# A change to a kernel

A Trainium2 kernel in raw Bass. Each change is traced through the code before it is run; then its result is given, and at the end why.

## The inputs

From the reference program:

~~~python
kernel_name = 'mk_decoder_postln_d1_seqx_r8_951b7f'
~~~

The reference program's inputs, by name, type and shape:

~~~text
x: float32 [32, 64, 256]
ctx_512: float32 [32, 64, 64]
L0_attn_Wq: float32 [256, 256]
L0_attn_Wk: float32 [256, 256]
L0_attn_Wv: float32 [256, 256]
L0_attn_Wg: float32 [256, 256]
L0_attn_Wp: float32 [256, 256]
L0_xattn_Wq: float32 [2048, 256]
L0_xattn_w_kc_q: float32 [16, 128, 192]
L0_xattn_w_kc_kv: float32 [16, 128, 64]
L0_xattn_W_qr: float32 [16, 192, 64]
L0_xattn_W_kr: float32 [16, 64, 64]
L0_xattn_Wo: float32 [256, 2048]
L0_ffn_gate_weight: float32 [32, 256]
L0_ffn_gate_up_proj: float32 [32, 192, 256]
L0_ffn_down_proj: float32 [32, 256, 96]
L0_ffn_layer_alpha: float32 []
~~~

## The kernel

This version passes the check below. Parts that the changes do not touch are left out, as marked.

~~~python
from contextlib import ExitStack
import numpy as np
import concourse.bass as bass
from concourse import mybir
F32 = mybir.dt.float32
F32R = mybir.dt.float32r
I32 = mybir.dt.int32
ALU = mybir.AluOpType
ACT = mybir.ActivationFunctionType
AX = mybir.AxisListType.X
P = 128
D = 256
KC = D // P
SEQ = 64
TOKENS = 32 * SEQ
TILES = 4
BT = TILES * P
BLOCKS = TOKENS // BT
SEQS = BT // SEQ
PAIRS = 8
DC = 64
DQ = 192
HALF = DQ // 2
EXPERTS = 32
INTER = 96
TOPK = 8
TAU = 0.05
GROUP = 4
ROWS = GROUP * INTER // P
SHARE = INTER // ROWS
GROUPS = EXPERTS // GROUP
GW = GROUP * INTER
LN_EPS = 1e-5
RMS_EPS = float(np.finfo(np.float32).eps)
RSQRT_SEED = 1597463007.0
def build(nc, a, out, c_dram):
    ctx = ExitStack()
    sb = lambda stack, name, shape, dt=F32: stack.enter_context(nc.sbuf_tensor(name, shape, dt))
    sem = lambda name: ctx.enter_context(nc.semaphore(name))
# ... lines 40 to 70 left out
    alpha = sb(att, "alpha", [P, 1])
    small = sb(att, "small", [P, 160])
    stats = sb(att, "stats", [P, TILES, 6])
    rt = sb(att, "rt", [P, 4, TILES, EXPERTS])
    top = sb(att, "top", [P, TILES, TOPK])
    rs = sb(att, "rs", [P, 8, TILES])
    ss = small[:, 0:4]
    nt = small[:, 12:24].rearrange("p (k t) -> p k t", t=4)
    mv = small[:, 4:12].rearrange("p (t c) -> p t c", c=2)
    mx = small[:, 24:56].rearrange("p (k h) -> p k h", h=16)
    sm = small[:, 56:88].rearrange("p (k h) -> p k h", h=16)
    neg = small[:, 88:89]
    qT, kT, gT = qkgv[:, 0:2], qkgv[:, 2:4], qkgv[:, 4:6]
    v = qkgv[:, 6:8].rearrange("p a (t d) -> p (a t) d", d=D)
    e = prod[:, 0:4, :].rearrange("p (k a) n -> p k (a n)", k=2)
    flat = roped[:, :, :, :].rearrange("p a b n -> p (a b n)")
    at = flat[:, 0:2048].rearrange("p (k r s) -> p k r s", k=2, s=P)
    ct = flat[:, 2048:3072].rearrange("p (r s) -> p r s", s=P)
    raw_wq = lq[:, :, :].rearrange("p r n -> p (r n)").rearrange("p (h c) -> p h c", h=16)
    raw_kcq = flat.rearrange("p (h q) -> p h q", h=16)
    x2f = x2T_all[:, :, :].rearrange("p c n -> p (c n)")
    l_qr = x2f[:, 0:3072].rearrange("p (r t n) -> p r t n", r=PAIRS, t=3)
    r_kr = x2f[:, 3072:4096].rearrange("p (r n) -> p r n", r=PAIRS)
    raw_wo = x2f.rearrange("p (h n) -> p h n", h=16)
    raw_kv = prod[:, 0:2, :].rearrange("p a n -> p (a n)").rearrange("p (h d) -> p h d", h=16)
    raw_w = [prod[:, i, :].rearrange("p (c n) -> p c n", n=D) for i in range(2, 6)]
    att.close()
    ffn = ExitStack()
# ... lines 99 to 109 left out
    h_lo = sb(ffn, "h_lo", [P, 3, BT], F32R)
    res = sb(ffn, "res", [P, BLOCKS, TILES, D])
    fst = sb(ffn, "fst", [P, TILES, 6])
    fsm = sb(ffn, "fsm", [P, 24])
    fscale = sb(ffn, "fscale", [P, BLOCKS, 2, TILES])
    fmv = fsm[:, 0:8].rearrange("p (t c) -> p t c", c=2)
    fnt = fsm[:, 8:20].rearrange("p (k t) -> p k t", t=4)
    ffn.close()
    acc = x2T_all
    GU = KC * 2 * GW
    def gate_up(w, kc, gu, j):
        o = (kc * 2 + gu) * GW + j * P
        return w[:, o:o + P]
    def down(w, j, m):
        o = GU + j * D + m * P
        return w[:, o:o + P]
    ps = ctx.enter_context(nc.psum_tensor("ps", [P, 8, 512], F32))
    bank = lambda i: ps[:, i, :]
    LOGITS = ps[:, 7, KC * P:KC * P + TILES * EXPERTS]
    LAST_LOGITS = ps[:, 4, 0:TILES * EXPERTS]
    s_ident, s_tables = sem("ident_loaded"), sem("tables_loaded")
    s_const, s_raw0, s_raw1, s_raw2, s_raw3 = map(sem, ("const_loaded", "raw_w_loaded", "raw_a_loaded", "raw_m_loaded", "raw_u_loaded"))
    s_whi, s_wlo = sem("w_hi_ready"), sem("w_lo_ready")
    s_zero = sem("zeros_ready")
    s_aps, s_ahi, s_alo = sem("a_in_psum"), sem("a_hi_ready"), sem("a_lo_ready")
    s_mps, s_m = sem("m_in_psum"), sem("m_ready")
    s_ups, s_u = sem("u_in_psum"), sem("u_ready")
    s_xb, s_xbfree = sem("x_loaded"), sem("x_buffer_free")
    s_kv, s_kvfree = sem("kv_loaded"), sem("kv_buffer_free")
    s_ss = sem("square_sums_ready")
    s_xn = sem("xn_ready")
# ... lines 141 to 164 left out
    s_fload = [sem("even_expert_weights_loaded"), sem("odd_expert_weights_loaded")]
    s_fhi, s_flo = sem("expert_weights_hi"), sem("expert_weights_lo")
    s_ctp, s_cT, s_cdram = sem("cT_in_psum"), sem("cT_ready"), sem("cT_stored")
    s_cb = [[sem(f"routing_rows_{w}_{n}_loaded") for n in range(BLOCKS)] for w in range(2)]
    s_yhi, s_ylo = sem("y_hi_ready"), sem("y_lo_ready")
    s_g, s_up = sem("gate_in_psum"), sem("up_in_psum")
    s_sg, s_su, s_hc = sem("silu_ready"), sem("silu_up_ready"), sem("hidden_ready")
    s_hhi, s_hlo = sem("hidden_hi_ready"), sem("hidden_lo_ready")
    s_d, s_acc = sem("down_step_done"), sem("accumulated")
    s_ft, s_scale, s_res, s_out = sem("ffn_out_in_psum"), sem("final_scale_ready"), sem("result_ready"), sem("result_stored")
    class Own:
        def __init__(self, eng, s):
            self.eng, self.s, self.n = eng, s, 0
        def step(self, ins):
            ins.then_inc(self.s, 1)
            self.n += 1
            return self.n
        def need(self, n=None):
            self.eng.wait_ge(self.s, self.n if n is None else n)
        def restart(self):
            self.need()
            self.eng.sem_clear(self.s)
            self.n = 0
    def split_matmuls(pe, dst, l_hi, l_lo, r_hi, r_lo, first, last, check=False):
        pe.matmul(dst, l_hi, r_hi, start=first, stop=False, skip_group_check=check)
        pe.matmul(dst, l_hi, r_lo, start=False, stop=False, skip_group_check=check)
        return pe.matmul(dst, l_lo, r_hi, start=False, stop=last, skip_group_check=check)
    def rsqrt(dve, own, value, y, t):
        own.need()
        own.step(dve.tensor_scalar(y.bitcast(I32), value.bitcast(I32), -0.5, RSQRT_SEED, ALU.mult, ALU.add))
        for _ in range(4):
            own.need()
            own.step(dve.tensor_tensor(t, y, y, ALU.mult))
            own.need()
            own.step(dve.scalar_tensor_tensor(out=t, in0=t, scalar=-0.5, in1=value, op0=ALU.mult, op1=ALU.mult))
            own.need()
            own.step(dve.scalar_tensor_tensor(out=y, in0=t, scalar=1.5, in1=y, op0=ALU.add, op1=ALU.mult))
    STEPS = 2 * BLOCKS * ROWS
    NB = 2 * BLOCKS
    def place(k):
        return k // (BLOCKS * ROWS) % 2, k // ROWS % BLOCKS, k % ROWS
    cols = lambda n: slice(n * BT, (n + 1) * BT)
    def over_groups(eng, body):
        body(0, True, False)
        with eng.Fori(0, GROUPS // 2 - 2) as i:
            body(i + 1, False, False)
        body(GROUPS // 2 - 1, False, True)
    C_BANKS = (6, 7, 5, 4)
    def turn_c(pe, n):
        if n == LAST:
            pe.wait_ge(s_c, BLOCKS)
        else:
            pe.wait_ge(s_kept, 32 * LAST + 1)
        for t in range(TILES):
            src = rt[:, 3, t, :] if n == LAST else c_all[:, TILES * n + t, :]
            mm = pe.transpose(ps[0:EXPERTS, C_BANKS[n], t * P:(t + 1) * P], src, ident[:])
        mm.then_inc(s_ctp, 1)
    def cT_out(act, n):
        act.wait_ge(s_q, 24 * BLOCKS)
        act.wait_ge(s_ctp, n + 1)
        act.activation(cT[0:EXPERTS, cols(n)], ps[0:EXPERTS, C_BANKS[n], :], ACT.Copy).then_inc(s_cT, 1)
    def y_hi_out(act, n):
        src = x2T[:] if n == LAST else x2T_all[:, :, cols(n)]
        if n == LAST:
            act.wait_ge(s_x2T, 4 * BLOCKS)
        else:
            act.wait_ge(s_q, 24 * BLOCKS)
            act.wait_ge(s_kept, 32 * LAST + 1)
        act.activation(y_hi[:, :, cols(n)], src, ACT.Copy).then_inc(s_yhi, 1)
    def y_lo_out(pool, n):
        src = x2T[:] if n == LAST else x2T_all[:, :, cols(n)]
        pool.wait_ge(s_yhi, n + 1)
        pool.tensor_tensor(y_lo[:, :, cols(n)], src, y_hi[:, :, cols(n)].bitcast(F32), ALU.subtract).then_inc(s_ylo, 1)
    def f_hi_out(act, w, part):
        s = slice(part * 768, (part + 1) * 768)
        act.activation(f_hi[:, w, s], f_raw[:, w, s], ACT.Copy).then_inc(s_fhi, 1)
    def f_lo_out(pool, w, g):
        pool.wait_ge(s_fhi, g * 3 + 3)
        pool.tensor_tensor(f_lo[:, w], f_raw[:, w], f_hi[:, w].bitcast(F32), ALU.subtract).then_inc(s_flo, 1)
    def h_lo_out(eng, done, k, used=True):
        eng.wait_ge(s_hhi, done + 1)
        if used:
            eng.wait_ge(s_d, done - 2)
        if eng is nc.gpsimd and k == POOL_STEP:
            eng.wait_ge(s_hlo, done)
        eng.tensor_tensor(h_lo[:, k % 3], hc[:, k % 2], h_hi[:, k % 3].bitcast(F32), ALU.subtract).then_inc(s_hlo, 1)
    TURN_C = 7
    X2_STEP, LOGITS_STEP, ROUTE_STEPS = 0, 1, (2, 4, 5)
    FINAL_BANKS = (4, 4, 0, 2)
    POOL_STEP = 17
    FINAL_STEP = 19
    def ffn_scalar(act, x2T_out):
        def body(it, first, last):
            base = it * STEPS
            def hi(k):
                act.wait_ge(s_hc, base + k + 1)
                if not first or k >= 3:
                    act.wait_ge(s_d, base + k - 2)
                act.activation(h_hi[:, k % 3], hc[:, k % 2], ACT.Copy).then_inc(s_hhi, 1)
            for k in range(STEPS):
                act.wait_ge(s_g, base + k + 1)
                if not first or k >= 2:
                    act.wait_ge(s_su, base + k - 1)
                act.activation(sg[:, k % 2], bank(2 * (k % 2)), ACT.Silu).then_inc(s_sg, 1)
                if not first or k >= 1:
                    hi(k - 1)
                if first and k == X2_STEP:
                    x2T_out(LAST, 2, 7)
                    x2T_out(LAST, 3, 5)
                if first and k == LOGITS_STEP:
                    act.wait_ge(s_lsub, BLOCKS)
                    act.activation(rt[:, 1], rt[:, 0], ACT.Exp).then_inc(s_lexp, 1)
                if first and k == 3:
                    y_hi_out(act, LAST)
                if first and k == TURN_C:
                    cT_out(act, LAST)
                if 4 <= k < 7:
                    if k == 4:
                        act.wait_ge(s_fload[1], it * 32 + 32)
                    f_hi_out(act, 1, k - 4)
                if 14 <= k < 17 and not last:
                    if k == 14:
                        act.wait_ge(s_fload[0], it * 32 + 64)
                        act.wait_ge(s_d, base + STEPS // 2)
                    f_hi_out(act, 0, k - 14)
                if last and k == FINAL_STEP + 3:
                    final_apply(0)
            if last:
                hi(STEPS - 1)
                final_apply(1)
                final_apply(2)
                final_apply(3)
        def final_apply(n):
            f = FINAL_BANKS[n]
            y = ps[:, f:f + 2, :].rearrange("p k (t d) -> p (k t) d", d=D)
            act.wait_ge(s_scale, n + 1)
            for t in range(TILES):
                act.activation(res[:, n, t], y[:, t], ACT.Identity, bias=fscale[:, n, 1, t:t + 1],
                               scale=fscale[:, n, 0, t:t + 1]).then_inc(s_res, 1)
        over_groups(act, body)
    def ffn_pool(pool):
        y_lo_out(pool, LAST)
        def body(it, first, last):
            f_lo_out(pool, 1, 2 * it + 1)
            if not last:
                f_lo_out(pool, 0, 2 * it + 2)
            else:
                for k in range(POOL_STEP, STEPS):
                    h_lo_out(pool, it * STEPS + k, k)
        over_groups(pool, body)
    def ffn_sync(sp, keep_x2):
        def load(w, g):
            sp.dma_start(f_raw[:, w, 0:GU], a["L0_ffn_gate_up_proj"][g]).then_inc(s_fload[w], 16)
            sp.dma_start(f_raw[:, w, GU:], a["L0_ffn_down_proj"][g]).then_inc(s_fload[w], 16)
        def load_c(w, g, n):
            rows = c_dram[g, :, cols(n)].unsqueeze(1).broadcast_to((GROUP, SHARE, BT))
            sp.dma_start(cb[:, w, cols(n)], rows).then_inc(s_cb[w][n], 16)
        def store_c(n):
            sp.wait_ge(s_cT, n + 1)
            sp.dma_start(c_dram.rearrange("g e t -> (g e) t")[:, cols(n)], cT[0:EXPERTS, cols(n)]).then_inc(s_cdram, 16)
            sp.wait_ge(s_cdram, 16 * n + 16)
            load_c(0, 0, n)
            load_c(1, 1, n)
# ... lines 328 to 336 left out
        with sp.Fori(0, GROUPS // 2 - 1) as it:
            for w in range(2):
                sp.wait_ge(s_flo, 2 * it + w + 1)
                load(w, 2 * it + w + 2)
            for w in range(2):
                for n in range(BLOCKS):
                    sp.wait_ge(s_hc, it * STEPS + w * (STEPS // 2) + ROWS * (n + 1))
                    load_c(w, 2 * it + w + 2, n)
        for n in range(BLOCKS):
            sp.wait_ge(s_res, TILES * (n + 1))
            sp.dma_start(out[n], res[:, n]).then_inc(s_out, 16)
        sp.wait_ge(s_out, 16 * BLOCKS)
    def ffn_vector(dve, own, shift_logits, route):
        dve.sem_inc(s_acc, 1)
        def final_norm(n, part):
            f = FINAL_BANKS[n]
            y = ps[:, f:f + 2, :].rearrange("p k (t d) -> p (k t) d", d=D)
            own.need()
            if part == 0:
                dve.wait_ge(s_ft, n + 1)
                for t in range(TILES):
                    own.step(dve.bn_stats(fst[:, t, :], y[:, t]))
            else:
                for t in range(TILES):
                    own.step(dve.bn_aggr(fmv[:, t, :], fst[:, t, :]))
                own.need()
                own.step(dve.tensor_scalar(fnt[:, 0], fmv[:, :, 1], LN_EPS, None, ALU.add))
                rsqrt(dve, own, fnt[:, 0], fscale[:, n, 0], fnt[:, 2])
                own.need()
                dve.scalar_tensor_tensor(out=fscale[:, n, 1], in0=fmv[:, :, 0], scalar=-1.0, in1=fscale[:, n, 0],
                                         op0=ALU.mult, op1=ALU.mult).then_inc(s_scale, 1)
                dve.wait_ge(s_scale, n + 1)
        def body(it, first, last):
            base = it * STEPS
            def lo(k):
                h_lo_out(dve, base + k, k, not first or k >= 3)
            def accumulate(nb):
                n = nb % BLOCKS
                if first and nb == LAST:
                    dve.wait_ge(s_kept, 32 * LAST + 17)
                dve.wait_ge(s_d, base + ROWS * (nb + 1))
                dve.wait_ge(s_acc, it * NB + nb + 1)
                dve.tensor_tensor(acc[:, :, cols(n)], acc[:, :, cols(n)], ps[:, 6:8, :], ALU.add).then_inc(s_acc, 1)
            for k in range(STEPS):
                if (k - 5) % ROWS == 0 and (not first or k >= 5):
                    accumulate((k - 5) // ROWS)
                w, n, j = place(k)
                dve.wait_ge(s_sg, base + k + 1)
                dve.wait_ge(s_up, base + k + 1)
                dve.tensor_tensor(su[:, k % 2], sg[:, k % 2], bank(2 * (k % 2) + 1), ALU.mult).then_inc(s_su, 1)
                if j == 0:
                    dve.wait_ge(s_cb[w][n], it * 16 + 16)
                if last and k >= POOL_STEP + 2:
                    dve.wait_ge(s_hlo, base + k - 1)
                dve.wait_ge(s_su, base + k + 1)
                dve.tensor_tensor(hc[:, k % 2], su[:, k % 2], cb[:, w, cols(n)], ALU.mult).then_inc(s_hc, 1)
                if (not first or k >= 1) and not (last and k > POOL_STEP):
                    lo(k - 1)
                if first and k == LOGITS_STEP:
                    shift_logits(LAST, LAST_LOGITS)
                if first and k in ROUTE_STEPS:
                    route(LAST, ROUTE_STEPS.index(k))
                if last and k in (FINAL_STEP + 1, FINAL_STEP + 2):
                    final_norm(0, k - FINAL_STEP - 1)
                if last and k == FINAL_STEP + 4:
                    final_norm(1, 0)
            if last:
                final_norm(1, 1)
                final_norm(2, 0)
                final_norm(2, 1)
                accumulate(NB - 1)
                final_norm(3, 0)
                final_norm(3, 1)
        over_groups(dve, body)
    def ffn_tensor(pe, turn_x2, logits):
        def body(it, first, last):
            base = it * STEPS
            def up(k):
                w, n, j = place(k)
                f = 2 * (k % 2)
                if k % (STEPS // 2) == 0:
                    pe.wait_ge(s_fhi, 3 * (2 * it + w) + 3)
                    pe.wait_ge(s_flo, 2 * it + w + 1)
# ... lines 420 to 423 left out
                if first and k == 1:
                    pe.wait_ge(s_at, 4 * BLOCKS)
                if not first or k >= 2:
                    pe.wait_ge(s_su, base + k - 1)
                for gu, s in ((0, s_g), (1, s_up)):
# ... lines 429 to 432 left out
            def dn(k):
                w, n, j = place(k)
                pe.wait_ge(s_hlo, base + k + 1)
                if first and k == 0:
                    pe.wait_ge(s_r2, 4 * BLOCKS)
                    pe.wait_ge(s_x2T, 4 * BLOCKS)
                if j == 0:
                    pe.wait_ge(s_acc, it * NB + k // ROWS + 1)
                for m in range(KC):
                    mm = split_matmuls(pe, bank(6 + m), down(f_hi[:, w], j, m), down(f_lo[:, w], j, m),
                                       h_hi[:, k % 3], h_lo[:, k % 3], j == 0, j == ROWS - 1)
                mm.then_inc(s_d, 1)
            def turn_out(n):
                pe.wait_ge(s_acc, GROUPS * BLOCKS - BLOCKS + n + 2)
                if n == 1:
                    pe.wait_ge(s_res, TILES)
                if n >= 2:
                    pe.wait_ge(s_su, GROUPS * BLOCKS * ROWS + n - LAST)
# ... lines 451 to 481 left out
    LAST = BLOCKS - 1
    def over_blocks(eng, linear, pairs, cross):
        linear(0)
        pairs(0, False, True)
        with eng.Fori(0, LAST - 1) as b:
            cross(b, True)
            pairs(b + 1, True, True)
        cross(LAST - 1, True)
        pairs(LAST, True, False)
        cross(LAST, False)
    @block.sync
    def _(sp):
        def load_x(b):
            sp.dma_start(xb[:], a["x"][b]).then_inc(s_xb, 16)
        def load_kv(b):
            for h in range(2):
                sp.dma_start(kv[64 * h:64 * h + 64, :, :], a["ctx_512"][b]).then_inc(s_kv, 16)
        load_x(0)
        sp.dma_start(ident[:], a["ident"]).then_inc(s_ident, 16)
        for i, name in enumerate(("L0_attn_Wq", "L0_attn_Wk", "L0_attn_Wv", "L0_attn_Wg")):
            sp.dma_start(raw_w[i], a[name]).then_inc(s_raw0, 16)
        qr, kr = a["L0_xattn_W_qr"], a["L0_xattn_W_kr"]
        sp.wait_ge(s_zero, 1)
        for dst, src in (
            (l_qr[0:64, :, 0, 0:96], qr[:, :, 0, 0:96]), (l_qr[0:64, :, 1, 0:96], qr[:, :, 0, 96:192]),
            (l_qr[64:128, :, 0, 96:128], qr[:, :, 1, 0:32]), (l_qr[64:128, :, 1, 96:128], qr[:, :, 1, 96:128]),
            (l_qr[64:128, :, 2, 0:64], qr[:, :, 1, 32:96]), (l_qr[64:128, :, 2, 64:128], qr[:, :, 1, 128:192]),
            (r_kr[0:64, :, 0:64], kr[:, :, 0, :]), (r_kr[64:128, :, 64:128], kr[:, :, 1, :]),
        ):
            sp.dma_start(dst, src).then_inc(s_raw2, 16)
        for dst, name in ((mask[:], "mask"), (ropek[:], "ropek"), (wp[:], "L0_attn_Wp")):
            sp.dma_start(dst, a[name]).then_inc(s_const, 16)
        load_kv(0)
        sp.dma_start(raw_kcq, a["L0_xattn_w_kc_q"]).then_inc(s_raw1, 16)
        sp.dma_start(raw_wq, a["L0_xattn_Wq"]).then_inc(s_raw1, 16)
        sp.wait_ge(s_wlo, 4)
        sp.dma_start(raw_kv, a["L0_xattn_w_kc_kv"]).then_inc(s_raw3, 16)
        for dst, name in ((ropeq[:], "ropeq"), (rev_index[:], "rev_index"), (gate_w[:], "L0_ffn_gate_weight")):
            sp.dma_start(dst, a[name]).then_inc(s_tables, 16)
        sp.dma_start(alpha[:], a["L0_ffn_layer_alpha"].broadcast_to((P, 1))).then_inc(s_tables, 16)
        sp.wait_ge(s_mps, PAIRS)
        sp.dma_start(raw_wo, a["L0_xattn_Wo"]).then_inc(s_raw3, 16)
        def keep_x2(b):
            sp.wait_ge(s_x2T, 4 * b + 4)
            sp.dma_start(x2T_all[:, :, bass.ts(b, BT)], x2T[:]).then_inc(s_kept, 16)
        def keep_c(b):
            sp.wait_ge(s_c, b + 1)
            sp.dma_start(c_all[:, bass.ts(b, TILES), :], rt[:, 3, :, :]).then_inc(s_kept, 16)
        def next_kv(b):
            sp.wait_ge(s_bd, 2 * b + 2)
            load_kv(b + 1)
        def next_x(b):
            sp.wait_ge(s_r1, 2 * b + 2)
            load_x(b + 1)
# ... lines 536 to 546 left out
    def _(pool):
        pool.memset(x2f, 0.0).then_inc(s_zero, 1)
        pool.memset(bd[:, :, :], 0.0).then_inc(s_zero, 1)
        pool.wait_ge(s_const, 3 * 16)
        pool.wait_ge(s_zero, 2)
        cosk = ropek[:, 0, :].unsqueeze(1).broadcast_to((P, SEQS, DC))
        def rope_kv(b):
            pool.wait_ge(s_kv, 32 * b + 32)
            for lo, src in ((0, 32), (32, 0)):
                sink = ropek[:, 1, lo:lo + 32].unsqueeze(1).broadcast_to((P, SEQS, 32))
                pool.tensor_tensor(kt[:, :, lo:lo + 32], kv[:, :, src:src + 32], sink, ALU.mult).then_inc(s_kprod, 1)
            pool.wait_ge(s_kprod, 3 * b + 2)
            pool.tensor_tensor(kv[:], kv[:], cosk, ALU.mult).then_inc(s_kprod, 1)
        def diagonal(b):
            pool.wait_ge(s_kprod, 3 * b + 3)
            for h in range(2):
                r = slice(64 * h, 64 * h + 64)
                if h:
                    pool.wait_ge(s_bd, 2 * b + 1)
                pool.tensor_tensor(bd[r, :, 64 * h:64 * h + 64], kv[r], kt[r], ALU.add).then_inc(s_bd, 1)
            pool.wait_ge(s_bd, 2 * b + 2)
        def linear(b):
            rope_kv(b)
            diagonal(b)
        def pairs(b, later, following):
            if later:
                pool.wait_ge(s_uo, 4 * b)
            for p in range(PAIRS):
                for k in range(3):
                    pool.wait_ge(s_rp, 24 * b + 3 * p + k + 1)
                    if p >= 2 and k == 0:
                        pool.wait_ge(s_qr, 8 * b + p - 1)
                    pool.tensor_tensor(roped[:, p % 2, k], prod[:, 2 * k], prod[:, 2 * k + 1], ALU.add)\
                        .then_inc(s_rope, 1)
        def cross(b, following):
            if following:
                rope_kv(b + 1)
                pool.wait_ge(s_seqfree, b + 1)
                diagonal(b + 1)
            else:
                for n in range(LAST):
                    y_lo_out(pool, n)
                    if n == 0:
                        f_lo_out(pool, 0, 0)
# ... lines 591 to 593 left out
    def _(act):
        def squares(b):
            act.wait_ge(s_xb, 16 * b + 16)
            for t in range(TILES):
                act.activation(xn[:, t], xb[:, t], ACT.Square, accum_out=ss[:, t:t + 1]).then_inc(s_ss, 1)
        def xT_hi_out(b, m, s_in, s_done):
            act.wait_ge(s_in, 2 * b + m + 1)
            act.activation(xT_hi[:, m], bank((6, 7)[m]), ACT.Copy).then_inc(s_done, 1)
        def tanh(b, i):
            act.wait_ge(s_pj, 8 * b + i + 1)
            act.activation(qkgv[:, (0, 1, 2, 3, 6, 7, 4, 5)[i]], bank(6 + i % 2), ACT.Tanh, scale=0.5).then_inc(s_th, 1)
        def x2T_out(b, t, f):
            act.wait_ge(s_x2t, 4 * b + t + 1)
            if t == 0:
                act.wait_ge(s_kept, 32 * b + 1)
            act.activation(x2T[:, :, t * P:(t + 1) * P],
                           ps[:, f, 0:KC * P].rearrange("p (c s) -> p c s", c=KC), ACT.Copy).then_inc(s_x2T, 1)
        def bdT_out(b, i):
            act.wait_ge(s_bdt, 2 * b + i + 1)
            act.activation(bdT[:, 4 * i:4 * i + 4, :].rearrange("p s n -> p (s n)"), bank(6 + i), ACT.Copy)\
                .then_inc(s_bdT, 1)
        def a_hi_out(k):
            p, kc = k // KC, k % KC
            act.wait_ge(s_aps, k + 1)
            act.activation(a_hi[:, kc, p, :], ps[:, k % 4, 0:384], ACT.Copy).then_inc(s_ahi, 1)
        def linear(b):
            squares(b)
            act.wait_ge(s_raw0, 64)
            for i in range(4):
                act.activation(w_hi[:, i], raw_w[i], ACT.Copy).then_inc(s_whi, 1)
            xT_hi_out(b, 0, s_xt, s_xthi)
            xT_hi_out(b, 1, s_xt, s_xthi)
            tanh(b, 0)
            tanh(b, 1)
            for p in range(PAIRS):
                act.wait_ge(s_mps, p + 1)
                act.activation(m_w[:, p, :], ps[:, 4 + p % 2, 0:384], ACT.Copy).then_inc(s_m, 1)
            for i in range(2, 8):
                tanh(b, i)
            for k in range(12):
                a_hi_out(k)
            for p in range(PAIRS):
                act.wait_ge(s_ups, p + 1)
                act.activation(u_w[:, p, :], ps[:, 4 + p % 2, 0:D], ACT.Copy).then_inc(s_u, 1)
            xT_hi_out(b, 0, s_x1t, s_x1hi)
            xT_hi_out(b, 1, s_x1t, s_x1hi)
            for k in range(12, 16):
                a_hi_out(k)
            bdT_out(b, 0)
            bdT_out(b, 1)
        def pairs(b, later, following):
            act.wait_ge(s_x1, 4 * b + 4)
            if later:
                x2T_out(b - 1, 2, 6)
            else:
                act.activation(x1[:], xn[:], ACT.Copy).then_inc(s_x1c, 1)
            for p in range(PAIRS):
# ... lines 651 to 662 left out
            def expo(t):
                for i in range(2):
                    w = e[:, t % 2, i * 512:(i + 1) * 512]
                    act.wait_ge(s_sub, 8 * b + 2 * t + i + 1)
                    act.activation(w, w, ACT.Exp).then_inc(s_exp, 1)
            def turned(t):
                act.wait_ge(s_tp, 4 * b + t + 1)
                act.activation(at[:, t % 2], ps[:, 2:4, :].rearrange("p k (r s) -> p (k r) s", s=P), ACT.Copy)\
                    .then_inc(s_at, 1)
            def context(t):
                for h in range(2):
                    act.wait_ge(s_av, 8 * b + 2 * t + h + 1)
                    act.activation(ct[:, :, 64 * h:64 * h + 64], bank(4 + h).rearrange("p (r s) -> p r s", s=SEQ),
                                   ACT.Copy).then_inc(s_ct, 1)
# ... lines 677 to 733 left out
    def _(dve):
        own = Own(dve, s_own_v)
        bc = lambda x, n: x.unsqueeze(2).broadcast_to((P, x.shape[1], n))
        def norm_rows(src, t0, n, s_done):
            for t in range(t0, t0 + n):
                own.step(dve.bn_stats(stats[:, t, :], src[:, t]))
            own.need()
            for t in range(t0, t0 + n):
                own.step(dve.bn_aggr(mv[:, t, :], stats[:, t, :]))
            own.need()
            val, y, w = (nt[:, k, t0:t0 + n] for k in range(3))
            own.step(dve.tensor_scalar(val, mv[:, t0:t0 + n, 1], LN_EPS, None, ALU.add))
            rsqrt(dve, own, val, y, w)
            own.need()
            for t in range(t0, t0 + n):
                dve.tensor_scalar(src[:, t], src[:, t], mv[:, t, 0:1], nt[:, 1, t:t + 1], ALU.subtract, ALU.mult)\
                    .then_inc(s_done, 1)
        def rms(b):
            dve.wait_ge(s_ss, 4 * b + 4)
            own.need()
            own.step(dve.tensor_scalar(nt[:, 0], ss, 1.0 / D, RMS_EPS, ALU.mult, ALU.add))
            rsqrt(dve, own, nt[:, 0], nt[:, 1], nt[:, 2])
            own.need()
            for t in range(TILES):
                dve.tensor_scalar(xn[:, t], xb[:, t], nt[:, 1, t:t + 1], None, ALU.mult).then_inc(s_xn, 1)
        def xT_lo_out(b, m, s_in, s_done):
            dve.wait_ge(s_in, 2 * b + m + 1)
            dve.tensor_tensor(xT_lo[:, m], bank(6 + m), xT_hi[:, m].bitcast(F32), ALU.subtract).then_inc(s_done, 1)
        def silu(b, i):
            dve.wait_ge(s_th, 8 * b + i + 1)
            dst = qkgv[:, (0, 1, 2, 3, 6, 7)[i]]
            dve.scalar_tensor_tensor(out=dst, in0=dst, scalar=1.0, in1=bank(6 + i % 2), op0=ALU.add, op1=ALU.mult)\
                .then_inc(s_pa, 1)
        def masked(b):
            dve.wait_ge(s_st, b + 1)
            dve.tensor_tensor(st[:].rearrange("p (t n) -> p t n", n=P), bank(6).rearrange("p (t n) -> p t n", n=P),
                              mask[:].unsqueeze(1).broadcast_to((P, TILES, P)), ALU.mult).then_inc(s_sm, 1)
        def gated(b, m):
            dve.wait_ge(s_ot, 2 * b + m + 1)
            dve.scalar_tensor_tensor(out=gT[:, m], in0=gT[:, m], scalar=1.0, in1=bank((7, 6)[m]),
                                     op0=ALU.add, op1=ALU.mult).then_inc(s_og, 1)
        def residual1(b, i):
            dve.wait_ge(s_y, 2 * b + i + 1)
            dve.scalar_tensor_tensor(
                out=xn[:, 2 * i:2 * i + 2], in0=bank(7 - i).rearrange("p (t n) -> p t n", n=D), scalar=1.0 / 16,
                in1=xb[:, 2 * i:2 * i + 2], op0=ALU.mult, op1=ALU.add).then_inc(s_r1, 1)
        def norm1(b):
            dve.wait_ge(s_r1, 2 * b + 2)
            own.need()
            norm_rows(xn, 0, TILES, s_x1)
        def a_lo_out(k):
            p, kc = k // KC, k % KC
            dve.wait_ge(s_ahi, k + 1)
            dve.tensor_tensor(a_lo[:, kc, p, :], ps[:, k % 4, 0:384], a_hi[:, kc, p, :].bitcast(F32), ALU.subtract)\
                .then_inc(s_alo, 1)
        def linear(b):
            rms(b)
            dve.wait_ge(s_raw0, 64)
            for i in range(4):
                dve.wait_ge(s_whi, i + 1)
                dve.tensor_tensor(w_lo[:, i], raw_w[i], w_hi[:, i].bitcast(F32), ALU.subtract).then_inc(s_wlo, 1)
            xT_lo_out(b, 0, s_xthi, s_xtlo)
            xT_lo_out(b, 1, s_xthi, s_xtlo)
            for i in range(6):
                silu(b, i)
            for k in range(4):
                a_lo_out(k)
            dve.wait_ge(s_const, 3 * 16)
            masked(b)
            for k in range(4, 8):
                a_lo_out(k)
            gated(b, 0)
            gated(b, 1)
            for k in range(8, 12):
                a_lo_out(k)
            residual1(b, 0)
            residual1(b, 1)
            norm1(b)
            xT_lo_out(b, 0, s_x1hi, s_x1lo)
            xT_lo_out(b, 1, s_x1hi, s_x1lo)
            for k in range(12, 16):
                a_lo_out(k)
            dve.wait_ge(s_tables, 4 * 16)
            own.step(dve.tensor_scalar(neg, alpha[:], 0.0, None, ALU.is_lt))
            own.restart()
        t64 = lambda ap: ap.rearrange("p (s n) -> p s n", n=SEQ)
        def times(dst, src, table, r=slice(0, P), o=slice(0, P)):
            return dve.tensor_tensor(
                t64(prod[o, dst, :]), t64(ps[r, src, :]),
                ropeq[r, table, :].unsqueeze(1).broadcast_to((r.stop - r.start, SEQS, SEQ)), ALU.mult)
# ... lines 824 to 863 left out
        def normalise(b, t):
            for i in range(2):
                dve.wait_ge(s_exp, 8 * b + 2 * t + i + 1)
                w = heads(e[:, t % 2, i * 512:(i + 1) * 512])
                own.need()
                own.step(dve.tensor_reduce(sm[:, 0, 8 * i:8 * i + 8], w, AX, ALU.add))
                own.need()
                own.step(dve.reciprocal(sm[:, 1, 8 * i:8 * i + 8], sm[:, 0, 8 * i:8 * i + 8]))
                own.need()
                dve.tensor_tensor(w, w, bc(sm[:, 1, 8 * i:8 * i + 8], SEQ), ALU.mult).then_inc(s_nrm, 1)
        def residual2(b, t, f):
            dve.wait_ge(s_uo, 4 * b + t + 1)
            if t == 0:
                dve.wait_ge(s_x1c, b + 1)
            dve.tensor_tensor(x1[:, t], ps[:, f, 0:D], x1[:, t], ALU.add).then_inc(s_r2, 1)
        def norm2(b, t):
            dve.wait_ge(s_r2, 4 * b + t + 1)
            own.need()
            norm_rows(x1, t, 1, s_x2)
# ... lines 883 to 885 left out
        def tt(o, x, y, op):
            own.need()
            own.step(dve.tensor_tensor(o, x, y, op))
        def red(o, x, op):
            own.need()
            own.step(dve.tensor_reduce(o, x, AX, op))
        def shift_logits(b, place):
            lg = place.rearrange("p (t x) -> p t x", x=EXPERTS)
            dve.wait_ge(s_lg, b + 1)
            red(row(0), lg, ALU.max)
            own.need()
            dve.tensor_tensor(r0, lg, rb(0), ALU.subtract).then_inc(s_lsub, 1)
        def route(b, part):
            if part == 0:
# ... lines 900 to 931 left out
            else:
# ... lines 933 to 944 left out
                dve.wait_ge(s_kept, 32 * b + 1)
                dve.tensor_tensor(r3, r2, rb(2), ALU.mult).then_inc(s_c, 1)
        def cross(b, following):
            n = b + 1
# ... lines 949 to 1000 left out
    def _(pe):
        def turn_x(b, m, s_in, s_done):
            for t in range(TILES):
                pe.wait_ge(s_in, 4 * b + t + 1)
                mm = pe.transpose(ps[:, 6 + m, t * P:(t + 1) * P], xn[:, t, m * P:(m + 1) * P], ident[:])
            mm.then_inc(s_done, 1)
        def projection(b, i):
            w, m = (0, 1, 2, 3)[i // 2], i % 2
            if i == 0:
                pe.wait_ge(s_xtlo, 2 * b + 2)
            if i >= 2:
                pe.wait_ge(s_pa, 6 * b + i - 1)
            if w == 2:
                for t in (2 * m, 2 * m + 1):
                    s = slice(t * P, (t + 1) * P)
                    for kc in range(KC):
                        mm = split_matmuls(pe, ps[:, 6 + m, (t % 2) * D:(t % 2 + 1) * D], xT_hi[:, kc, s],
                                           xT_lo[:, kc, s], w_hi[:, w, kc, :], w_lo[:, w, kc, :],
                                           kc == 0, kc == KC - 1)
            else:
                s = slice(m * P, (m + 1) * P)
                for kc in range(KC):
                    mm = split_matmuls(pe, bank(6 + m), w_hi[:, w, kc, s], w_lo[:, w, kc, s], xT_hi[:, kc, :],
                                       xT_lo[:, kc, :], kc == 0, kc == KC - 1)
            mm.then_inc(s_pj, 1)
        def self_scores(b):
            pe.wait_ge(s_th, 8 * b + 7)
            for t in range(TILES):
                s = slice(t * P, (t + 1) * P)
                for kc in range(KC):
                    mm = pe.matmul(ps[:, 6, s], kT[:, kc, s], qT[:, kc, s], start=kc == 0, stop=kc == KC - 1)
            mm.then_inc(s_st, 1)
        def self_context(b, m):
            if m == 0:
                pe.wait_ge(s_th, 8 * b + 8)
                pe.wait_ge(s_pa, 6 * b + 6)
                pe.wait_ge(s_sm, b + 1)
            for t in range(TILES):
                s = slice(t * P, (t + 1) * P)
                mm = pe.matmul(ps[:, 7 - m, s], v[:, t, m * P:(m + 1) * P], st[:, s], start=True, stop=True)
            mm.then_inc(s_ot, 1)
        def attn_out(b, i):
            pe.wait_ge(s_og, 2 * b + 2)
            for t in (2 * i, 2 * i + 1):
                for kc in range(KC):
                    mm = pe.matmul(ps[:, 7 - i, (t % 2) * D:(t % 2 + 1) * D], gT[:, kc, t * P:(t + 1) * P],
                                   wp[:, kc, :], start=kc == 0, stop=kc == KC - 1)
            mm.then_inc(s_y, 1)
        def turn_kv(b, i):
            pe.wait_ge(s_bd, 2 * b + 2)
            pe.wait_ge(s_x1lo, 2 * b + i + 1)
            for q in range(4 * i, 4 * i + 4):
                mm = pe.transpose(ps[:, 6 + i, (q % 4) * P:(q % 4 + 1) * P], bd[:, q, :], ident[:])
            mm.then_inc(s_bdt, 1)
        def fold_m():
            pe.wait_ge(s_raw2, 8 * 16)
            for p in range(PAIRS):
                if p >= 2:
                    pe.wait_ge(s_m, p - 1)
                for t in range(3):
                    mm = pe.matmul(ps[:, 4 + p % 2, t * P:(t + 1) * P], l_qr[:, p, t, :], r_kr[:, p, :],
                                   start=True, stop=True)
                mm.then_inc(s_mps, 1)
        def fold_a(k0, k1):
            pe.wait_ge(s_raw1, 32)
            for k in range(k0, k1):
                p, kc = k // KC, k % KC
                if k >= 4:
                    pe.wait_ge(s_alo, k - 3)
                o = ps[:, k % 4, 0:384]
                l = [raw_wq[:, 2 * p + h, kc * P:(kc + 1) * P] for h in range(2)]
                w0 = raw_kcq[:, 2 * p, :].rearrange("p (g q) -> p g q", g=2)
                w1 = raw_kcq[:, 2 * p + 1, :].rearrange("p (g q) -> p g q", g=2)
                ab = o[:, 0:256].rearrange("p (g q) -> p g q", g=2)
                pe.matmul(ab[:, :, 0:96], l[0], w0, start=True, stop=True)
                pe.matmul(ab[:, :, 96:128], l[1], w1[:, :, 0:32], start=True, stop=True)
                pe.matmul(o[:, 256:384].rearrange("p (g q) -> p g q", g=2), l[1], w1[:, :, 32:96],
                          start=True, stop=True).then_inc(s_aps, 1)
        def fold_u():
            pe.wait_ge(s_raw3, 32)
            pe.wait_ge(s_m, PAIRS)
            for p in range(PAIRS):
                if p >= 2:
                    pe.wait_ge(s_u, p - 1)
                for h in range(2):
                    mm = pe.matmul(ps[64 * h:64 * h + 64, 4 + p % 2, 0:D], raw_kv[:, 2 * p + h, :],
                                   raw_wo[:, 2 * p + h, :], start=True, stop=True)
                mm.then_inc(s_ups, 1)
        def turn_x2(b, t, f):
            pe.wait_ge(s_x2, 4 * b + t + 1)
            for m in range(KC):
                mm = pe.transpose(ps[:, f, m * P:(m + 1) * P], x1[:, t, m * P:(m + 1) * P], ident[:])
            mm.then_inc(s_x2t, 1)
        def logits(b, place):
            pe.wait_ge(s_x2T, 4 * b + 4)
            for t in range(TILES):
                for kc in range(KC):
                    mm = pe.matmul(place[:, t * EXPERTS:(t + 1) * EXPERTS], x2T[:, kc, t * P:(t + 1) * P],
                                   gate_w[:, kc, :], start=kc == 0, stop=kc == KC - 1)
            mm.then_inc(s_lg, 1)
        def linear(b):
            pe.wait_ge(s_ident, 16)
            turn_x(b, 0, s_xn, s_xt)
            turn_x(b, 1, s_xn, s_xt)
            pe.wait_ge(s_wlo, 4)
            projection(b, 0)
            projection(b, 1)
            fold_m()
            for i in range(2, 8):
                projection(b, i)
            fold_a(0, 4)
            self_scores(b)
            fold_a(4, 8)
            self_context(b, 0)
            self_context(b, 1)
            fold_a(8, 12)
            pe.wait_ge(s_const, 3 * 16)
            attn_out(b, 0)
            attn_out(b, 1)
            fold_u()
            turn_x(b, 0, s_x1, s_x1t)
            turn_x(b, 1, s_x1, s_x1t)
            fold_a(12, 16)
            turn_kv(b, 0)
            turn_kv(b, 1)
            pe.wait_ge(s_u, PAIRS)
            pe.wait_ge(s_alo, PAIRS * KC)
            pe.wait_ge(s_tables, 4 * 16)
            pe.sem_inc(s_kept, 1)
# ... lines 1130 to 1181 left out
            def turn(t):
                for p in range(PAIRS):
                    if p % 4 == 0:
                        pe.wait_ge(s_nrm, 8 * b + 2 * t + p // 4 + 1)
                    mm = pe.transpose(ps[:, 2 + p // 4, (p % 4) * P:(p % 4 + 1) * P], e[:, t % 2, p * P:(p + 1) * P],
                                      ident[:])
                mm.then_inc(s_tp, 1)
# ... lines 1189 to 1201 left out
            def project(t):
                f = 4 if following else 6
                pe.wait_ge(s_ct, 8 * b + 2 * t + 2)
                if not following and t >= 1:
                    pe.wait_ge(s_r2, 4 * b + t)
                for p in range(PAIRS):
                    mm = pe.matmul(ps[:, f, 0:D], ct[:, p, :], u_w[:, p, :], start=p == 0, stop=p == PAIRS - 1)
                mm.then_inc(s_uo, 1)
            def xout(t):
                if following:
                    pe.wait_ge(s_ct, 8 * b + 6)
                if t >= 1:
                    pe.wait_ge(s_x2T, 4 * b + t)
                turn_x2(b, t, 5 if following else 7)
# ... lines 1216 to 1284 left out
def _constants():
# ... lines 1286 to 1289 left out
    def table(dim):
        inv = (f(1.0) / np.power(f(10000.0), np.arange(0, dim, 2, dtype=f) / f(dim))).astype(f)
        ang = np.repeat(np.arange(SEQ, dtype=f)[:, None] * inv[None, :], 2, axis=1)
        return np.sin(ang).astype(f), np.cos(ang).astype(f)
# ... lines 1294 to 1302 left out
    c["ropek"] = np.ascontiguousarray(np.tile(np.stack([cos, sin], axis=1), (2, 1, 1))).astype(f)
    c["rev_index"] = np.tile(np.arange(EXPERTS, 0, -1, dtype=f)[None], (P, 1))
    return c
def kernel(**inputs):
# ... lines 1307 to 1329 left out
    aps = {n: nc.dram_tensor("in_" + n, v.shape, mybir.dt.from_np(v.dtype), kind="ExternalInput").ap()
           for n, v in arrays.items()}
    out = nc.dram_tensor("out", (BLOCKS, P, TILES, D), F32, kind="ExternalOutput").ap()
    c_dram = nc.dram_tensor("routing", (GROUPS, GROUP, TOKENS), F32).ap()
# ... lines 1334 to 1337 left out
~~~

## The check

Each version is built for the chip and then run in the instruction-level simulator with its race detector on. The run must end, and the outputs must be finite and agree with the reference within bounds. A version can fail by a data race, a semaphore race, a deadlock, NaN or inf, wrong values, a read of memory that it has not written, or a refusal by the build. The simulator fills memory that was never written with NaN and refuses most reads of bytes that still belong to an earlier tile.

## Change 1, to the kernel above

~~~diff
--- before.py
+++ after.py
@@ -80,6 +80,7 @@
     mx = small[:, 24:56].rearrange("p (k h) -> p k h", h=16)
     sm = small[:, 56:88].rearrange("p (k h) -> p k h", h=16)
     neg = small[:, 88:89]
+    half = small[:, 89:90]
     qT, kT, gT = qkgv[:, 0:2], qkgv[:, 2:4], qkgv[:, 4:6]
     v = qkgv[:, 6:8].rearrange("p a (t d) -> p (a t) d", d=D)
     e = prod[:, 0:4, :].rearrange("p (k a) n -> p k (a n)", k=2)
@@ -128,7 +129,8 @@
     LOGITS = ps[:, 7, KC * P:KC * P + TILES * EXPERTS]
     LAST_LOGITS = ps[:, 4, 0:TILES * EXPERTS]
     s_ident, s_tables = sem("ident_loaded"), sem("tables_loaded")
-    s_const, s_raw0, s_raw1, s_raw2, s_raw3 = map(sem, ("const_loaded", "raw_w_loaded", "raw_a_loaded", "raw_m_loaded", "raw_u_loaded"))
+    s_raw0 = [sem(f"raw_w{c}_loaded") for c in "qkvg"]
+    s_const, s_raw1, s_raw2, s_raw3 = map(sem, ("const_loaded", "raw_a_loaded", "raw_m_loaded", "raw_u_loaded"))
     s_whi, s_wlo = sem("w_hi_ready"), sem("w_lo_ready")
     s_zero = sem("zeros_ready")
     s_aps, s_ahi, s_alo = sem("a_in_psum"), sem("a_hi_ready"), sem("a_lo_ready")
@@ -171,6 +173,7 @@
     s_sg, s_su, s_hc = sem("silu_ready"), sem("silu_up_ready"), sem("hidden_ready")
     s_hhi, s_hlo = sem("hidden_hi_ready"), sem("hidden_lo_ready")
     s_d, s_acc = sem("down_step_done"), sem("accumulated")
+    s_res_end = sem("last_tiles_ready")
     s_ft, s_scale, s_res, s_out = sem("ffn_out_in_psum"), sem("final_scale_ready"), sem("result_ready"), sem("result_stored")
     class Own:
         def __init__(self, eng, s):
@@ -189,14 +192,17 @@
         pe.matmul(dst, l_hi, r_hi, start=first, stop=False, skip_group_check=check)
         pe.matmul(dst, l_hi, r_lo, start=False, stop=False, skip_group_check=check)
         return pe.matmul(dst, l_lo, r_hi, start=False, stop=last, skip_group_check=check)
-    def rsqrt(dve, own, value, y, t):
+    def rsqrt(dve, own, value, y, t, half=None):
         own.need()
         own.step(dve.tensor_scalar(y.bitcast(I32), value.bitcast(I32), -0.5, RSQRT_SEED, ALU.mult, ALU.add))
-        for _ in range(4):
+        for _ in range(3):
             own.need()
-            own.step(dve.tensor_tensor(t, y, y, ALU.mult))
-            own.need()
-            own.step(dve.scalar_tensor_tensor(out=t, in0=t, scalar=-0.5, in1=value, op0=ALU.mult, op1=ALU.mult))
+            if half is not None:
+                own.step(dve.scalar_tensor_tensor(out=t, in0=y, scalar=half, in1=y, op0=ALU.mult, op1=ALU.mult))
+            else:
+                own.step(dve.tensor_tensor(t, y, y, ALU.mult))
+                own.need()
+                own.step(dve.scalar_tensor_tensor(out=t, in0=t, scalar=-0.5, in1=value, op0=ALU.mult, op1=ALU.mult))
             own.need()
             own.step(dve.scalar_tensor_tensor(out=y, in0=t, scalar=1.5, in1=y, op0=ALU.add, op1=ALU.mult))
     STEPS = 2 * BLOCKS * ROWS
@@ -253,6 +259,9 @@
     FINAL_BANKS = (4, 4, 0, 2)
     POOL_STEP = 17
     FINAL_STEP = 19
+    def final_sum(n):
+        f = FINAL_BANKS[n]
+        return ps[:, f:f + 2, :].rearrange("p k (t d) -> p (k t) d", d=D)
     def ffn_scalar(act, x2T_out):
         def body(it, first, last):
             base = it * STEPS
@@ -295,10 +304,9 @@
                 final_apply(2)
                 final_apply(3)
         def final_apply(n):
-            f = FINAL_BANKS[n]
-            y = ps[:, f:f + 2, :].rearrange("p k (t d) -> p (k t) d", d=D)
+            y = final_sum(n)
             act.wait_ge(s_scale, n + 1)
-            for t in range(TILES):
+            for t in range(2 if n == LAST else TILES):
                 act.activation(res[:, n, t], y[:, t], ACT.Identity, bias=fscale[:, n, 1, t:t + 1],
                                scale=fscale[:, n, 0, t:t + 1]).then_inc(s_res, 1)
         over_groups(act, body)
@@ -343,14 +351,15 @@
                     sp.wait_ge(s_hc, it * STEPS + w * (STEPS // 2) + ROWS * (n + 1))
                     load_c(w, 2 * it + w + 2, n)
         for n in range(BLOCKS):
-            sp.wait_ge(s_res, TILES * (n + 1))
+            sp.wait_ge(s_res, TILES * (n + 1) - 2 * (n == LAST))
+            if n == LAST:
+                sp.wait_ge(s_res_end, 2)
             sp.dma_start(out[n], res[:, n]).then_inc(s_out, 16)
         sp.wait_ge(s_out, 16 * BLOCKS)
     def ffn_vector(dve, own, shift_logits, route):
         dve.sem_inc(s_acc, 1)
         def final_norm(n, part):
-            f = FINAL_BANKS[n]
-            y = ps[:, f:f + 2, :].rearrange("p k (t d) -> p (k t) d", d=D)
+            y = final_sum(n)
             own.need()
             if part == 0:
                 dve.wait_ge(s_ft, n + 1)
@@ -403,10 +412,14 @@
             if last:
                 final_norm(1, 1)
                 final_norm(2, 0)
+                accumulate(NB - 1)
                 final_norm(2, 1)
-                accumulate(NB - 1)
                 final_norm(3, 0)
                 final_norm(3, 1)
+                y = final_sum(LAST)
+                for t in (2, 3):
+                    dve.tensor_scalar(res[:, LAST, t], y[:, t], fmv[:, t, 0:1], fscale[:, LAST, 0, t:t + 1],
+                                      ALU.subtract, ALU.mult).then_inc(s_res_end, 1)
         over_groups(dve, body)
     def ffn_tensor(pe, turn_x2, logits):
         def body(it, first, last):
@@ -499,7 +512,7 @@
         load_x(0)
         sp.dma_start(ident[:], a["ident"]).then_inc(s_ident, 16)
         for i, name in enumerate(("L0_attn_Wq", "L0_attn_Wk", "L0_attn_Wv", "L0_attn_Wg")):
-            sp.dma_start(raw_w[i], a[name]).then_inc(s_raw0, 16)
+            sp.dma_start(raw_w[i], a[name]).then_inc(s_raw0[i], 16)
         qr, kr = a["L0_xattn_W_qr"], a["L0_xattn_W_kr"]
         sp.wait_ge(s_zero, 1)
         for dst, src in (
@@ -618,11 +631,14 @@
             act.activation(a_hi[:, kc, p, :], ps[:, k % 4, 0:384], ACT.Copy).then_inc(s_ahi, 1)
         def linear(b):
             squares(b)
-            act.wait_ge(s_raw0, 64)
-            for i in range(4):
+            def w_hi_out(i):
+                act.wait_ge(s_raw0[i], 16)
                 act.activation(w_hi[:, i], raw_w[i], ACT.Copy).then_inc(s_whi, 1)
+            w_hi_out(0)
             xT_hi_out(b, 0, s_xt, s_xthi)
             xT_hi_out(b, 1, s_xt, s_xthi)
+            for i in range(1, 4):
+                w_hi_out(i)
             tanh(b, 0)
             tanh(b, 1)
             for p in range(PAIRS):
@@ -743,7 +759,9 @@
             own.need()
             val, y, w = (nt[:, k, t0:t0 + n] for k in range(3))
             own.step(dve.tensor_scalar(val, mv[:, t0:t0 + n, 1], LN_EPS, None, ALU.add))
-            rsqrt(dve, own, val, y, w)
+            if n == 1:
+                own.step(dve.tensor_scalar(half, mv[:, t0:t0 + n, 1], LN_EPS, -0.5, ALU.add, ALU.mult))
+            rsqrt(dve, own, val, y, w, half if n == 1 else None)
             own.need()
             for t in range(t0, t0 + n):
                 dve.tensor_scalar(src[:, t], src[:, t], mv[:, t, 0:1], nt[:, 1, t:t + 1], ALU.subtract, ALU.mult)\
@@ -788,12 +806,14 @@
                 .then_inc(s_alo, 1)
         def linear(b):
             rms(b)
-            dve.wait_ge(s_raw0, 64)
-            for i in range(4):
+            def w_lo_out(i):
                 dve.wait_ge(s_whi, i + 1)
                 dve.tensor_tensor(w_lo[:, i], raw_w[i], w_hi[:, i].bitcast(F32), ALU.subtract).then_inc(s_wlo, 1)
+            w_lo_out(0)
             xT_lo_out(b, 0, s_xthi, s_xtlo)
             xT_lo_out(b, 1, s_xthi, s_xtlo)
+            for i in range(1, 4):
+                w_lo_out(i)
             for i in range(6):
                 silu(b, i)
             for k in range(4):
@@ -1102,10 +1122,11 @@
             pe.wait_ge(s_ident, 16)
             turn_x(b, 0, s_xn, s_xt)
             turn_x(b, 1, s_xn, s_xt)
-            pe.wait_ge(s_wlo, 4)
+            pe.wait_ge(s_wlo, 1)
             projection(b, 0)
             projection(b, 1)
             fold_m()
+            pe.wait_ge(s_wlo, 4)
             for i in range(2, 8):
                 projection(b, i)
             fold_a(0, 4)
~~~

### Trace

**1. The diff, in order.**
- `half = small[:, 89:90]`: a new one-column view.
- `s_raw0` becomes four semaphores; the `map` unpacks four names.
- `s_res_end` is new.
- `rsqrt` runs 3 rounds instead of 4, with an optional `half` form.
- `final_sum(n)` names the view of `ps[:, f:f+2]`.
- `final_apply(LAST)` handles tiles 0 and 1 only; sync waits `s_res` 14 and `s_res_end` 2.
- ffn vector: `accumulate(NB - 1)` goes before `final_norm(2, 1)`, and two `tensor_scalar` write `res[:, 3, 2:4]`.
- sync increments `s_raw0[i]`.
- scalar and vector `linear`: weight splits 1..3 move after the xT splits.
- `norm_rows` computes `half` when n is 1.
- tensor: `s_wlo` 1 before projections 0 and 1, then 4 after `fold_m`.

**2. Does column 89 belong to anyone?** The printed views cover ss 0:4, mv 4:12, nt 12:24, mx 24:56, sm 56:88 and neg 88:89, and `small` has 160 columns. Nothing printed holds 89. The view lives in the attention stack beside `nt` and `mv`; its last read comes before the last reads of `nt` and `mv` in the same norm, so it needs no longer lifetime than they do.

**3. Semaphore names.** The four names map to const, a, m, u in the right order, so `s_raw1`, `s_raw2` and `s_raw3` keep their meaning. The f-string gives `raw_wq_loaded`, `raw_wk_loaded`, `raw_wv_loaded` and `raw_wg_loaded`, all distinct from the rest. Four semaphores are added net. Each has one DMA of 16 behind it, so `act.wait_ge(s_raw0[i], 16)` can be met only by the full landing of that weight.

**4. Three rounds: enough?** The seed is the 0x5f3759df constant, off by about 3.4%. A Newton step maps error e to about 1.5e²: 1.8e-3, then 4.6e-6, then about 3e-11, below fp32 rounding. The Vector engine converts the integer to fp32, which costs up to 64 counts or so in the bit pattern, a few parts in a million of the seed. Three rounds reach fp32 accuracy.

**5. The `half` form.** `half` = (var + eps) * -0.5. The step `out=t, in0=y, scalar=half, in1=y` gives t = -0.5·v·y², and the next gives y = (t + 1.5)·y, the same formula as before. Shapes: `mv[:, t0:t0+1, 1]` is [P,1] and `half` is [P,1]; `y` and `t` are [P,1]. A pointer scalar in SBUF at fp32 is legal on this engine.

Ordering: `val` and `half` are written back to back, neither reading the other. `rsqrt` opens with `own.need()`, which waits for the latest count and covers both. Each round has one need, the `t` step, the shared `own.need()`, then the `y` step. In the else branch the shared need also separates its second step from the `y` step. Is `half` overwritten while an old read is open? The next `norm2` begins with `own.need()`, after steps that counted those reads. Four-tile `norm1` and `rms` pass None, so they never touch it.

**6. Own counts.** Fewer steps are counted, but `n` is kept by the Python object and waited as such. `linear` ends with `own.restart()`, and the looped ffn body takes no own step when neither `first` nor `last`. The restart inside `pairs` or `cross` is in omitted lines; no constant of the printed code names a count of this semaphore.

**7. Opening, scalar and vector.** Scalar: squares, w_hi 0, xT_hi 0 and 1, w_hi 1, 2, 3, tanh 0 and 1, m copies. Vector: rms, w_lo 0, xT_lo 0 and 1, w_lo 1, 2, 3, silu.

`s_whi` still rises in order 1, 2, 3, 4 and `w_lo_out(i)` waits i+1. The removed vector wait on `s_raw0` guarded reads of `raw_w[i]`: those now follow `s_whi` ≥ i+1, incremented at completion of the scalar copy that itself waited for `s_raw0[i]`. The chain is DMA, scalar, vector, so the read is ordered.

**8. Opening, tensor.** With `s_wlo` ≥ 1, projections 0 and 1 read `w` = 0 only, that is `w_hi[:, 0]` and `w_lo[:, 0]`. `projection(0)` also waits `s_xtlo` 2, which keeps the vector reads of banks 6 and 7 before its writes. `fold_m` uses banks 4 and 5, `l_qr` and `r_kr`; it waits `s_raw2` 128. Then `s_wlo` 4 precedes projection 2, the first use of `w` = 1.

**9. Is there a cycle?** `fold_m` at p = 2 waits `s_m` 1; the scalar copy for that follows w_hi 1..3 and tanh 0 and 1, which need DMAs already issued and `s_pj` 2, given by projections 0 and 1. Vector's w_lo 1..3 need `s_whi` 4 and xT_lo, both supplied. Sync's `s_wlo` 4 now also needs `s_xt`, hence x and ident, issued earlier on that queue. Nothing waits backwards.

**10. Early m copies.** `m_w` may now be written before w_lo 1..3 are done. Its allocation is left out; the raw weights sit in `prod` slots 2..5, and no printed line aliases `m_w` to them. `raw_kv` and `raw_wo` still follow `s_wlo` 4 on sync.

**11. Moved accumulate.** It waits `s_d` for all 24 steps of the last body and `s_acc` 32. Could step 23 depend on `final_norm(2, 1)`? `dn(23)` needs `s_hlo`, done by Pool after `s_hhi`; scalar runs `hi(STEPS - 1)` before `final_apply(1)`. `turn_out(1)` waits `s_res` 4, given by `final_apply(0)`, far earlier. The rest of the tensor order is omitted, but `final_norm(2, 0)` already passed `s_ft` 3 beforehand. Then `s_acc` reaches 33, which is what `turn_out(3)` waits for (32 - 4 + 3 + 2). The move only releases it sooner. `fst` and `fmv` are untouched by accumulate, and `final_norm(2, 1)` opens with `own.need()`.

**12. The shared last apply.** `FINAL_BANKS[3]` is 2, so the view spans banks 2 and 3; 512 columns hold two tiles of 256, so tiles 0 and 1 are bank 2, tiles 2 and 3 bank 3. Do the two engines meet in a bank? The Trainium skill says even two reads by different engines of one bank and quadrant raise a collision. Scalar reads t = 0, 1 only, bank 2; vector reads t = 2, 3, bank 3. Scalar's earlier applies read banks 4, 5 and 0, 1. Disjoint.

Data: `s_ft` 4 was waited in `final_norm(3, 0)`; `fmv` and `fscale[:, 3, 0]` were completed by `own.need()` before the `s_scale` instruction, and `s_scale` 4 is waited. (y − mean)·rstd equals rstd·y − mean·rstd.

**13. Storing.** `s_res` reaches 12 after applies 0..2, then 14; sync waits 16 − 2 = 14 for n = 3 and `s_res_end` 2. Both writers of `res[:, 3]` are complete before the DMA. For n < 3 the waits are 4, 8, 12 as before.

**14. Weighing.** No fault was met. The riskiest new access is vector's read of the last final sum beside scalar's, closed by `for t in range(2 if n == LAST else TILES)` against `for t in (2, 3)`, which split at the bank edge. What remains open is the omitted allocation and waits. The forecast is a pass.

Verdict before the run: it passes the check (chance of passing: 90 in 100).

### Result

The version passed the check.

## Why change 1 passed

A near version failed with a semaphore race:

~~~text
SemaphoreRace: DVE (I-4304) increments semaphore 200:result_ready from 12 to 13 and is not ordered after SP (I-278)'s wait for it >= 8, which can be met by Activation (I-1652) (incremented it to 5), Activation (I-1653) (incremented it to 6), Activation (I-1654) (incremented it to 7), Activation (I-1655) (incremented it to 8) and also by Activation (I-1652) (incremented it to 5), Activation (I-1653) (incremented it to 6), Activation (I-1654) (incremented it to 7) and this update: on hardware the wait may pass after either.
~~~

From that version to this one (the hunks that bear on the fault; 3 others are left out):

~~~diff
--- before.py
+++ after.py
@@ -173,4 +174,5 @@
     s_hhi, s_hlo = sem("hidden_hi_ready"), sem("hidden_lo_ready")
     s_d, s_acc = sem("down_step_done"), sem("accumulated")
+    s_res_end = sem("last_tiles_ready")
     s_ft, s_scale, s_res, s_out = sem("ffn_out_in_psum"), sem("final_scale_ready"), sem("result_ready"), sem("result_stored")
     class Own:
@@ -347,5 +352,7 @@
                     load_c(w, 2 * it + w + 2, n)
         for n in range(BLOCKS):
-            sp.wait_ge(s_res, TILES * (n + 1))
+            sp.wait_ge(s_res, TILES * (n + 1) - 2 * (n == LAST))
+            if n == LAST:
+                sp.wait_ge(s_res_end, 2)
             sp.dma_start(out[n], res[:, n]).then_inc(s_out, 16)
         sp.wait_ge(s_out, 16 * BLOCKS)
@@ -413,5 +420,5 @@
                 for t in (2, 3):
                     dve.tensor_scalar(res[:, LAST, t], y[:, t], fmv[:, t, 0:1], fscale[:, LAST, 0, t:t + 1],
-                                      ALU.subtract, ALU.mult).then_inc(s_res, 1)
+                                      ALU.subtract, ALU.mult).then_inc(s_res_end, 1)
         over_groups(dve, body)
     def ffn_tensor(pe, turn_x2, logits):
~~~

The easiest place to break was the counting of finished tiles. The vector engine now writes `res[:, LAST, t]` for t = 2, 3, while ACT writes all the other tiles and SP stores block by block on `s_res`. The near version had those two `tensor_scalar` end in `.then_inc(s_res, 1)`.

Its message shows the fault. SP's wait for `result_ready` >= 8 can be met by ACT's increments to 5, 6, 7 and 8, or by those to 5, 6, 7 plus the DVE one. In the printed code, the vector engine reaches these writes after waiting only on its own `s_scale` 4 and earlier work. The one printed tie to `s_res` is `pe.wait_ge(s_res, TILES)`, which is 4. So nothing printed holds it behind the applies of blocks 1 and 2, and SP could store block 1 with a tile missing.

This version ends them in `.then_inc(s_res_end, 1)`. Every printed increment of `s_res` is then ACT's, 4, 8, 12 and 14 in its own order, and SP's last block also needs `s_res_end` 2. The deciding rule, whose breach the message shows: an increment that a >= wait did not count, but that could meet it in place of one that it counted, must be ordered after that wait or after the increments that the wait counted.

The bank split, scalar in bank 2 and vector in bank 3, also keeps the shared last apply clean.

The trace in hindsight. The forecast was right. Step 13 decides the case, with 14 for `s_res` and 2 for `s_res_end`, but it only counts them: it never asks whether a second engine incrementing `s_res` could stand in for ACT at 8 or 12, which is what the near version got wrong. Step 14 names the bank split as the riskiest access instead; step 12 closes that correctly. The recounts of 24 steps, `s_acc` 32 then 33, and the three Newton rounds hold.

Steps 6, 10 and 11 rested partly on left-out lines: the restart in `pairs` or `cross`, the place of `m_w`, and the rest of the tensor order. The pass settles these for the simulator only; nothing was run on a chip.

To carry over. When part of a counted job moves to a second engine, check whether its increments could satisfy an earlier wait on the same semaphore in place of the first engine's; here a semaphore of its own, waited on as well, removes that.
